# Causal latent attention with rotary keys, then shared and top-two routed experts

A Trainium2 kernel in raw Bass, and a series of changes to it. Each change is traced through the code, then its result is given.

`attention` computes causal latent attention for eight batches of 512 tokens and leaves normalised rows in the SBUF tensor `res`. `experts` first forms gate logits in eight groups of four token tiles, passed between PE, ACT and DVE through alternating PSUM banks, and then runs 31 tiles of 512 rows: four shared, 23 routed, four shared. While tile 0 runs, the steps of `route` on DVE, with `ranks` on PE and one exponential on ACT, choose two experts per token and compute `slot`, `owner_i` and `wt`. Weights are split by ACT into a high part (`w_hi`) and by DVE into a low part (`w_lo`), and GPSIMD scatters the rows to DRAM, counted by `sent`. Within each block, cross-engine order is kept by hand-written semaphore counts.

## The inputs

The reference program's inputs, by name, type and shape:

~~~text
L0_attn_x: float32 [8, 512, 256]
L0_attn_W_DQ: float32 [256, 64]
L0_attn_W_UQ: float32 [64, 256]
L0_attn_W_QR: float32 [64, 128]
L0_attn_W_DKV: float32 [256, 64]
L0_attn_W_UK: float32 [64, 256]
L0_attn_W_UV: float32 [64, 256]
L0_attn_W_KR: float32 [256, 8]
L0_attn_W_O: float32 [256, 256]
L0_ffn_gate_w: float32 [256, 8]
L0_ffn_gate_b: float32 [8]
L0_ffn_w1: float32 [8, 256, 1024]
L0_ffn_b1: float32 [8, 1024]
L0_ffn_w2: float32 [8, 1024, 256]
L0_ffn_b2: float32 [8, 256]
L0_ffn_ws1: float32 [256, 1024]
L0_ffn_bs1: float32 [1024]
L0_ffn_ws2: float32 [1024, 256]
L0_ffn_bs2: float32 [256]
~~~

## The kernel

This version passes the check below. Parts that the changes do not touch are left out, as marked.

~~~python
from contextlib import ExitStack
import numpy as np
import concourse.bass as bass
from concourse import mybir
F32 = mybir.dt.float32
F32R = mybir.dt.float32r
I32 = mybir.dt.int32
ALU = mybir.AluOpType
ACT = mybir.ActivationFunctionType
AX_X = mybir.AxisListType.X
P = 128
B, S, D = 8, 512, 256
T = B * S
NT = T // P
H, DH, DR = 16, 16, 8
LAT = 64
SLOT = 32
HG = P // SLOT
G = H // HG
KB = S // P
DC = D // P
SCALE = 1.0 / float(np.sqrt(np.float32(DH + DR)))
E, HID = 8, 1024
TOP = 2
TS = 512
TILES = TOP * T // TS + E - 1
SLOTS = TILES * TS
CLIP = 80.0
EPS = 1e-5
COLS = [S - P * j for j in range(KB)]
AT = [0, S, 2 * S, S + COLS[1]]
EW = sum(COLS)
SCORE_AT = [0, S, 3 * S - COLS[2], 2 * S]
SCORE_FROM = [0, P, 2 * P, 2 * P]
PARTS = 3
AHEAD = 3
def attention(nc, x, xT, w_down, w_q, w_kv, w_kr, w_o, rope, masks, res, slots_in):
    C_AT, KR_AT, FLIP_AT, KRB_AT, V_AT = 1, 2, 3, 3, 15
    QA_AT, QB_AT, KK_AT = {5: 0, 6: 1, 9: 2, 10: 3}, {5: 0, 6: 1, 9: 2, 10: 3}, {5: 0, 6: 1, 9: 2, 10: 3}
    HIGH_AT, LOW_AT = {7: (0,), 8: (1,), 14: (2, 3)}, {8: (0,), 9: (1,), 15: (2, 3)}
    O_AT = {13: 0, 14: 1}
    PLACE_AT = {0: 1, 1: 2, 2: 3}
    with ExitStack() as ctx:
        def sb(name, shape, dt=F32):
            return ctx.enter_context(nc.sbuf_tensor(name, shape, dt))
        def sem(name):
            return ctx.enter_context(nc.semaphore(name))
# ... lines 48 to 76 left out
        ps = ctx.enter_context(nc.psum_tensor("ps", [P, 8, S], F32))
        SC, PROJ, PV = 0, 3, 6
# ... lines 79 to 95 left out
        CONSTS = 10
        PICKED = HG * (DH + 1)
        STACK = 16 * HG * 2 * PARTS
        @block.sync
        def _(sp):
            def load_xt(b):
                sp.dma_start(xt[:, :, :], xT[:, :, bass.ds(b * S, S)]).then_inc(xt_in, 16)
            def stack(b, pair, first=False):
                last = G * b + 2 * pair + 1
                if not first:
# ... lines 106 to 114 left out
            def batch(b, load):
                if load:
                    sp.wait_ge(kr_ready, 2 * b + 4)
                    load_xt(b + 2)
                for pair in range(2):
                    stack(b + 1, pair)
# ... lines 121 to 134 left out
            for b in range(B):
                sp.dma_start(res[:, b * KB:(b + 1) * KB, :], x[:, b * KB:(b + 1) * KB, :]).then_inc(rows_in, 16)
            with sp.Fori(0, B - 2) as b:
                batch(b, True)
# ... lines 139 to 147 left out
        def _(pe):
            def latents(b):
                pe.wait_ge(xt_in, 16 * (b + 1))
                for k in range(DC):
                    mm = pe.matmul(ps[:, PROJ, :], wd[:, k, :], xt[:, k, :], start=k == 0, stop=k == DC - 1)
                mm.then_inc(c_ready, 1)
            def rotary_keys(b, r):
                for k in range(DC):
                    mm = pe.matmul(ps[:, PROJ + 1 + r, :], wkr[:, k, r, :], xt[:, k, :],
                                   start=k == 0, stop=k == DC - 1)
                mm.then_inc(kr_ready, 1)
            def values(b):
                pe.wait_ge(ct_done, b + 1)
                for t in range(KB):
                    mm = pe.matmul(ps[:, PROJ + 1 + t // 2, (t % 2) * D:(t % 2) * D + D], cT[LAT:P, t * P:(t + 1) * P],
                                   wkv[LAT:P, G * P:], start=True, stop=True)
                    if t % 2:
                        mm.then_inc(v_ready, 1)
            def queries(b, g):
                if g:
                    pe.wait_ge(q_read, G * b + g)
                pe.matmul(ps[:, PROJ, :], wq[:, g, 0, :], cT[0:LAT, :], start=True, stop=True).then_inc(q_ready, 1)
            def partners(b, g):
                if g:
                    pe.wait_ge(partners_read, G * b + g)
                pe.matmul(ps[:, PROJ + 1, :], wq[:, g, 1, :], cT[0:LAT, :], start=True, stop=True).then_inc(q_ready, 1)
            def keys(b, g):
                if g:
                    pe.wait_ge(k_read, G * b + g)
                pe.matmul(ps[:, PROJ + 2, :], wkv[LAT:P, g * P:(g + 1) * P], cT[LAT:P, :],
                          start=True, stop=True).then_inc(k_ready, 1)
            def scores(b, h, first=False):
                if h % (2 * HG) == 0:
                    pe.wait_ge(stacked, STACK * (2 * b + h // (2 * HG) + 1))
                for j in range(KB):
# ... lines 183 to 187 left out
                    if j % 2:
                        mm.then_inc(s_ready if j == 3 else s01_ready, 1)
            def weigh(b, h, first=False):
                g, i = h // HG, h % HG
                if i == 0:
# ... lines 193 to 200 left out
            def turn(b, g):
                pe.wait_ge(ot_done, G * b + g + 1)
                for t in range(KB):
                    mm = pe.matmul(ps[:, PV + g % 2, t * PICKED:(t + 1) * PICKED], ot[:, g % 2, t * P:(t + 1) * P],
                                   pick[:, 0:PICKED], start=True, stop=True)
                mm.then_inc(turned, 1)
            def flip(b):
                pe.wait_ge(normed, G * (b + 1))
                for c in range(DC):
                    for t in range(KB):
                        mm = pe.matmul(ps[:, PROJ + c, t * P:(t + 1) * P], onq[:, t, c * P:(c + 1) * P], ident[:, :],
                                       start=True, stop=True)
                    mm.then_inc(flipped, 1)
            def output(b, half):
                pe.wait_ge(on_done, DC * (b + 1))
                bank = PROJ + (0 if half else 2)
                for t in range(2 * half, 2 * half + 2):
                    for c in range(DC):
                        mm = pe.matmul(ps[:, bank, (t % 2) * D:(t % 2) * D + D], on[:, c, t * P:(t + 1) * P],
                                       wo[:, c, :], start=c == 0, stop=c == DC - 1)
                mm.then_inc(a_ready, 1)
            def batch(b, first=False, last=False):
                for h in range(H):
                    if h + AHEAD < H:
# ... lines 225 to 301 left out
        def _(act):
            def latents(b):
                act.wait_ge(c_ready, b + 1)
                act.activation(cT[:, :], ps[:, PROJ, :], ACT.Copy).then_inc(ct_done, 1)
            def values(b, first=False):
                for n in range(2):
                    if n == 0 and not first:
                        act.wait_ge(v_placed, G * b)
                    act.wait_ge(v_ready, 2 * b + n + 1)
                    act.activation(vnext[:, 2 * n:2 * n + 2, :, :],
                                   ps[:, PROJ + 1 + n, :].rearrange("p (t h d) -> p t h d", t=2, h=H),
                                   ACT.Copy).then_inc(v_done, 1)
            def place_values(b, g, first=False):
                if not first:
                    act.wait_ge(pv_done, H * (b - 1) + HG * (g + 1))
                act.wait_ge(v_done, 2 * b + 2)
                act.activation(v[:, :, HG * g:HG * (g + 1), 0:DH],
                               vnext[:, :, HG * g:HG * (g + 1), :], ACT.Copy).then_inc(v_placed, 1)
            def high_parts(b, g, first=False):
                n = G * b + g
                if g % 2 == 0 and not first:
                    act.wait_ge(stacked, STACK * (2 * b + g // 2))
                act.wait_ge(q_done, n + 1)
                act.activation(qhi[:, g % 2, :], qt[:, g % 2, :], ACT.Copy).then_inc(hi_done, 1)
                act.wait_ge(k_read, n + 1)
                act.activation(khi[:, g % 2, :], kt[:, g % 2, :], ACT.Copy).then_inc(hi_done, 1)
            def exps(b, h, first=False):
                act.wait_ge(s01_ready, H * b + h + 1)
                if not (first and h < 4):
                    act.wait_ge(pv_done, H * b + h - 3)
                act.activation(e[:, h % 4, 0:AT[2] - P], ps[:, SC:SC + 2, :].rearrange("p a s -> p (a s)")[:, 0:AT[2] - P],
                               ACT.Exp, scale=SCALE).then_inc(exp01_done, 1)
                act.wait_ge(s_ready, H * b + h + 1)
                act.activation(e[:, h % 4, AT[2] - P:EW], ps[:, SC + 2, P:], ACT.Exp, scale=SCALE).then_inc(exp_done, 1)
            def outputs(b, g, first=False):
                act.wait_ge(pv_done, H * b + HG * (g + 1))
                if not (first and g < 2):
                    act.wait_ge(turned, G * b + g - 1)
                act.activation(ot[:, g % 2, :], ps[:, PV + g % 2, :], ACT.Copy).then_inc(ot_done, 1)
            def flips(b):
                for c in range(DC):
                    act.wait_ge(flipped, DC * b + c + 1)
                    act.activation(on[:, c, :], ps[:, PROJ + c, :], ACT.Copy).then_inc(on_done, 1)
            def batch(b, first=False, last=False):
                for h in range(H):
                    if h + AHEAD < H:
# ... lines 348 to 381 left out
        @block.gpsimd
        def _(pool):
            def rotate(b, g):
                n = G * b + g
                pool.wait_ge(partners_read, n + 1)
                pool.tensor_tensor(qt[:, g % 2, :], qt[:, g % 2, :], sinpart[:, g % 2, :], ALU.add).then_inc(q_done, 1)
            def mask(b, h):
                pool.wait_ge(clip_done, H * b + h + 1)
                a = e[:, h % 4, 0:2 * S].rearrange("p (a s) -> p a s", a=2)[:, :, 0:P]
                c = e[:, h % 4, AT[3]:AT[2] + P].rearrange("p (a s) -> p a s", a=2)
                pool.tensor_tensor(a, a, causal[:, :, :], ALU.mult)
                pool.tensor_tensor(c, c, causal[:, :, :], ALU.mult).then_inc(mask_done, 1)
            def deviations(b):
                pool.wait_ge(var_done, b + 1)
                pool.tensor_tensor(rstd[:, :], var[:, :], minus_half[:, :], ALU.pow).then_inc(rstd_done, 1)
            def batch(b, first=False, last=False):
                for h in range(H):
                    if h + AHEAD < H:
                        mask(b, h + AHEAD)
                    elif not last:
                        mask(b + 1, h + AHEAD - H)
                    if h in QB_AT and not last:
                        rotate(b + 1, QB_AT[h])
                    if O_AT.get(h) == 1 and not first:
                        deviations(b - 1)
            pool.memset(v[:, :, :, DH:], 1.0).then_inc(ones_set, 1)
            pool.memset(minus_half[:, :], -0.5)
            pool.memset(zeros[:, :, :], 0.0).then_inc(zeros_set, 1)
            pool.wait_ge(consts_in, 16 * CONSTS)
            for g in range(2):
                rotate(0, g)
# ... lines 413 to 422 left out
        def _(dve):
            low, high = float(np.exp(-CLIP * SCALE)), float(np.exp(CLIP * SCALE))
            def rotary_keys(b, first=False):
                if not first:
                    dve.wait_ge(k_read, G * b)
                dve.wait_ge(kr_ready, 2 * b + 1)
                dve.tensor_tensor(kr[:, :], ps[:, PROJ + 1, :], cs[:, 0, :], ALU.mult).then_inc(kr_steps, 1)
            def rotary_keys_partners(b):
                dve.wait_ge(kr_ready, 2 * b + 2)
                dve.tensor_tensor(krsin[:, :], ps[:, PROJ + 2, :], cs[:, 1, :], ALU.mult).then_inc(kr_steps, 1)
                dve.wait_ge(kr_steps, 3 * b + 2)
                dve.tensor_tensor(kr[:, :], kr[:, :], krsin[:, :], ALU.add).then_inc(kr_steps, 1)
            def queries(b, g, first=False):
                n = G * b + g
                if not (first and g < 2):
                    dve.wait_ge(lo_done, 2 * n - 2)
                dve.wait_ge(q_ready, 2 * n + 1)
                dve.tensor_tensor(qt[:, g % 2, :], ps[:, PROJ, :], cs[:, 0, :], ALU.mult).then_inc(q_read, 1)
            def partners(b, g):
                dve.wait_ge(q_ready, 2 * (G * b + g) + 2)
                dve.tensor_tensor(sinpart[:, g % 2, :], ps[:, PROJ + 1, :], cs[:, 1, :], ALU.mult).then_inc(partners_read, 1)
            def keys(b, g):
                if g == 0:
                    dve.wait_ge(kr_steps, 3 * b + 3)
                dve.wait_ge(k_ready, G * b + g + 1)
                dve.tensor_tensor(kt[:, g % 2, :], ps[:, PROJ + 2, :], kr[:, :], ALU.add).then_inc(k_read, 1)
            def low_parts(b, g, first=False):
                n = G * b + g
                if g % 2 == 0 and not first:
# ... lines 452 to 456 left out
            def clip(b, h):
                dve.wait_ge(exp_done, H * b + h + 1)
                dve.tensor_scalar(e[:, h % 4, :], e[:, h % 4, :], high, low, ALU.min, ALU.max).then_inc(clip_done, 1)
            def normalise(b, g, first=False):
                n = G * b + g
                if g == 0 and not first:
# ... lines 463 to 480 left out
            def variance(b):
                dve.wait_ge(consts_in, 16 * CONSTS)
                dve.wait_ge(bn_done, KB * b + KB)
                for t in range(KB):
                    dve.bn_aggr(mv[:, t, :], bn[:, t, :]).then_inc(mv_done, 1)
                dve.wait_ge(mv_done, KB * (b + 1))
                dve.tensor_scalar(var[:, :], mv[:, :, 1], EPS, None, ALU.add).then_inc(var_done, 1)
            def layernorm(b):
                dve.wait_ge(rstd_done, b + 1)
                for t in range(KB):
                    dve.tensor_scalar(res[:, bass.ds(b * KB + t, 1), :].rearrange("p a d -> p (a d)"), row[:, t, :],
                                      mv[:, t, 0:1], rstd[:, t:t + 1], ALU.subtract, ALU.mult)
            def batch(b, first=False, last=False):
                for h in range(H):
                    if h + AHEAD < H:
# ... lines 496 to 547 left out
def experts(nc, res, slots_in, slots_out, w1, w2, b1, b2, gate_w, gate_b, masks, numbers, out):
    C = TS // P
    HC = HID // P
    HEAD = 4
    LAST = HEAD + TILES
    END = T // TS + TILES
    PIECE = DC * HID // HC * 2
    HALF = HC // 2
    RANKS = 4
    with ExitStack() as ctx:
        def sb(name, shape, dt=F32):
            return ctx.enter_context(nc.sbuf_tensor(name, shape, dt))
        def sem(name):
            return ctx.enter_context(nc.semaphore(name))
        w1raw, w2raw = sb("w1raw", [P, DC, HID]), sb("w2raw", [P, HC, D])
        w1hi, w1lo = sb("w1hi", [P, 2, DC, HID], F32R), sb("w1lo", [P, 2, DC, HID], F32R)
        w2hi, w2lo = sb("w2hi", [P, 2, HC, D], F32R), sb("w2lo", [P, 2, HC, D], F32R)
        bias1, bias2 = sb("bias1", [P, 2, HC]), sb("bias2", [P, 2, D])
        rows = sb("rows", [P, 2, C, D])
        xhi, xlo = sb("xhi", [P, 2, DC, TS], F32R), sb("xlo", [P, 2, DC, TS], F32R)
# ... lines 568 to 580 left out
        gap, den = sb("gap", [P, NT]), sb("den", [P, NT])
        wt = sb("wt", [P, TOP, NT])
        slotf, slot = sb("slotf", [P, TOP, NT]), sb("slot", [P, TOP, NT], I32)
        count, tiles_i, tiles_f = sb("count", [P, E]), sb("tiles_i", [P, E], I32), sb("tiles_f", [P, E])
        tiles_upto, base = sb("tiles_upto", [P, E]), sb("base", [P, E])
        passed, owner, owner_i = sb("passed", [P, TILES, E]), sb("owner", [P, TILES]), sb("owner_i", [P, TILES], I32)
        back = sb("back", [P, 4, TOP, D])
        bn, mv = sb("bn2", [P, 2, 6]), sb("mv2", [P, 2, 2])
        var, rstd, minus_half = sb("var2", [P, 2]), sb("rstd2", [P, 2]), sb("minus_half2", [P, 1])
        fin = sb("fin", [P, 4, D])
        ps = ctx.enter_context(nc.psum_tensor("ps2", [P, 8, 512], F32))
        consts_in, minus_set = sem("consts_in2"), sem("minus_set")
        gt_ready, gt_done, lg_ready, lg_done = sem("gt_ready"), sem("gt_done"), sem("lg_ready"), sem("lg_done")
        lt_ready, lt_done = sem("lt_ready"), sem("lt_done")
        route_step, gap_done, gap_exp, both_done, ranks_ready, slots_known = (
            sem("route_step"), sem("gap_done"), sem("gap_exp"), sem("both_done"), sem("ranks_ready"), sem("slots_known"))
        sent = [sem(f"sent{n}") for n in range(2)]
        GROUP = 16 * TOP * C
        w1_in, w2_in, b_in, x_in = sem("w1_in"), sem("w2_in"), sem("b_in"), sem("x_in2")
        w_hi, w_lo = sem("w_hi"), sem("w_lo")
        tr_ready, xhi_done, xlo_done = sem("tr_ready"), sem("xhi_done"), sem("xlo_done")
        m1_ready, gelu_done, hhi_done, h_done = sem("m1_ready"), sem("gelu_done"), sem("hhi_done"), sem("h_done")
        y_ready, ysum, y_done, y_out = sem("y_ready"), sem("ysum"), sem("y_done"), sem("y_out")
        back_in = [sem(f"back_in{n}") for n in range(4)]
        c_step, var_done, rstd_done, fin_done = sem("c_step"), sem("var_done2"), sem("rstd_done2"), sem("fin_done")
        fin_out = [sem(f"fin_out{n}") for n in range(4)]
        block = ctx.enter_context(nc.Block())
        CONSTS = 6
        def slots_tile(dram, at):
            return dram.rearrange("s d -> (s d)")[bass.ds(at, TS * D)].rearrange("(p c d) -> p c d", p=P, c=C)
        def is_shared(s):
            return s < HEAD or s >= LAST
        def tokens(s):
            n = (s if s < HEAD else s - TILES) * C
            return range(n, n + C)
        LAG = 4
        LASTS = END - LAST
        @block.sync
        def _(sp):
            def load_w1(src):
                sp.dma_start(w1raw[:, :, :], src).then_inc(w1_in, 16)
            def load_w2(src):
                sp.dma_start(w2raw[:, :, :], src).then_inc(w2_in, 16)
            def load_b(e, u):
                sp.dma_start(bias1[:, u, :], b1[bass.ds(e, 1)].rearrange("e p c -> p (e c)")).then_inc(b_in, 16)
                sp.dma_start(bias2[:, u, :], b2[bass.ds(e, 1), :].to_broadcast([P, D])).then_inc(b_in, 16)
            def w1_of(e):
                return w1[bass.ds(e, 1)].rearrange("e (k p) n -> p (e k) n", p=P)
            def w2_of(e):
                return w2[bass.ds(e, 1)].rearrange("e (c p) n -> p (e c) n", p=P)
# ... lines 631 to 636 left out
            load_b(E, 1)
            def prefetch(s, u, shared_next=False):
                r = s + 1 - HEAD
                at = r * TS * D if isinstance(r, int) else sp.snap(r * (TS * D))
                e = E if shared_next else sp.value_load(owner_i[0:1, bass.ds(r, 1)], min_val=0, max_val=E - 1)
                sp.wait_ge(w_lo, HC * r + HALF)
                load_w1(w1_of(e))
                if not shared_next:
                    sp.wait_ge(x_in, 16 * r)
                    sp.wait_ge(tr_ready, 2 * s)
                    sp.dma_start(rows[:, 1 - u, :, :], slots_tile(slots_in, at)).then_inc(x_in, 16)
                sp.wait_ge(w_lo, HC * r + HC)
                load_w2(w2_of(e))
                sp.wait_ge(y_done, s)
                sp.wait_ge(b_in, 32 * (r + 1))
                load_b(e, 1 - u)
                return r
            def store(s, u):
                r = s - HEAD
                at = r * TS * D if isinstance(r, int) else sp.snap(r * (TS * D))
                sp.wait_ge(y_out, 16 * r + 32)
                sp.wait_ge(y_done, s + 1)
                sp.dma_start(slots_tile(slots_out, at), ys[:, u, :, :]).then_inc(y_out, 16)
            sp.sem_inc(y_out, 32)
            sp.wait_ge(slots_known, 1)
            e = sp.value_load(owner_i[0:1, 0:1], min_val=0, max_val=E - 1)
            sp.wait_ge(w_lo, HALF)
            load_w1(w1_of(e))
            sp.wait_ge(w_lo, HC)
            load_w2(w2_of(e))
            sp.wait_ge(b_in, 32)
            load_b(e, 0)
            for n in range(2):
                sp.wait_ge(sent[n], GROUP * NT // C // 2)
            sp.dma_start(rows[:, 0, :, :], slots_tile(slots_in, 0)).then_inc(x_in, 16)
            prefetch(HEAD, 0)
            with sp.Fori(0, (TILES - 3) // 2) as i:
                for u in (1, 0):
                    s = HEAD + 2 * i + (1 if u else 2)
                    prefetch(s, u)
                    store(s - 1, 1 - u)
            prefetch(LAST - 2, 1)
            store(LAST - 3, 0)
# ... lines 680 to 688 left out
        def _(pe):
            pe.wait_ge(consts_in, 16 * CONSTS)
            Q = NT // C
            for q in range(Q + 2):
                if q < Q:
# ... lines 694 to 696 left out
                    for k in range(DC):
                        for c in range(C):
                            mm = pe.transpose(ps[:, 2 * u + k, c * P:(c + 1) * P],
                                              res[:, C * q + c, k * P:(k + 1) * P], ident[:, :])
                        mm.then_inc(gt_ready, 1)
                if 1 <= q <= Q:
# ... lines 703 to 717 left out
            def ranks():
                pe.wait_ge(both_done, 1)
                pe.matmul(ps[:, RANKS, 0:NT * E], before[:, :], both[:, :, :].rearrange("p t e -> p (t e)"),
                          start=True, stop=True)
                pe.matmul(ps[:, RANKS, NT * E:2 * NT * E], ones[:, :], both[:, :, :].rearrange("p t e -> p (t e)"),
                          start=True, stop=True).then_inc(ranks_ready, 1)
            def turn(s, u):
                if not is_shared_now:
                    pe.wait_ge(x_in, 16 * (s - HEAD + 1))
                for k in range(DC):
                    for c in range(C):
                        src = res[:, tokens(s)[c], :] if is_shared_now else rows[:, u, c, :]
                        mm = pe.transpose(ps[:, 6 + k, c * P:(c + 1) * P], src[:, k * P:(k + 1) * P], ident[:, :])
                    mm.then_inc(tr_ready, 1)
            def up(s, u, w, c, load=None):
                if c == 0:
                    pe.wait_ge(xhi_done, 2 * s + 2)
                    pe.wait_ge(xlo_done, 2 * s + 2)
                    if load is not None:
                        pe.wait_ge(w_lo, HC * load + HALF)
                cols = slice(c * P, (c + 1) * P)
                n = 0
# ... lines 740 to 743 left out
                mm.then_inc(m1_ready, 1)
            def down(s, u, w, c, load=None):
                if c == 0 and load is not None:
                    pe.wait_ge(w_lo, HC * load + HC)
                pe.wait_ge(h_done, HC * s + c + 1)
                for q in range(C):
                    to = ps[:, 2 + 2 * u + q // 2, (q % 2) * D:(q % 2) * D + D]
                    for n, (a, b) in enumerate(((hhi, w2hi), (hhi, w2lo), (hlo, w2hi))):
                        mm = pe.matmul(to, a[:, c % 2, q * P:(q + 1) * P], b[:, w, c, :],
                                       start=c == 0 and n == 0 and q % 2 == 0, stop=c == HC - 1 and n == 2,
                                       skip_group_check=True)
                if c == HC - 1:
                    mm.then_inc(y_ready, 1)
            def tile(s, u, w, load, nxt, routing=False):
                nonlocal is_shared_now
                for c in range(HC):
                    if c < HC - 1:
                        up(s, u, w, c + 1)
                    elif nxt:
                        up(s + 1, nxt[0], nxt[1], 0, nxt[2])
                    down(s, u, w, c, load)
                    if c == 3 and nxt:
                        is_shared_now = nxt[3]
                        turn(s + 1, nxt[0])
                    if c == 0 and routing:
                        ranks()
            is_shared_now = True
            pe.wait_ge(lg_done, Q)
            turn(0, 0)
            up(0, 0, 1, 0, 0)
            for s in range(HEAD):
                tile(s, s % 2, 1, 0, ((s + 1) % 2, 1, 0, True) if s < HEAD - 1 else (0, 0, 1, False), routing=s == 0)
            with pe.Fori(0, (TILES - 1) // 2) as i:
                for u in range(2):
                    s, load = HEAD + 2 * i + u, 2 * i + u + 1
                    tile(s, u, u, load, (1 - u, 1 - u, load + 1, False))
            tile(LAST - 1, 0, 0, TILES, (1, 1, TILES + 1, True))
            for s in range(LAST, END):
                tile(s, s % 2, 1, TILES + 1, ((s + 1) % 2, 1, TILES + 1, True) if s < END - 1 else None)
        def split(eng, load, w, c, lo):
            if c < HALF:
                k, cols = c // 2, slice((c % 2) * 512, (c % 2) * 512 + 512)
                raw, hi, low = w1raw[:, k, cols], w1hi[:, w, k, cols], w1lo[:, w, k, cols]
            else:
                n = 2 * (c - HALF)
                raw, hi, low = w2raw[:, n:n + 2, :], w2hi[:, w, n:n + 2, :], w2lo[:, w, n:n + 2, :]
            if lo:
                eng.wait_ge(w_hi, HC * load + c + 1)
                eng.tensor_tensor(low, raw, hi.bitcast(F32), ALU.subtract).then_inc(w_lo, 1)
            else:
                if c == 0:
                    eng.wait_ge(w1_in, 16 * (load + 1))
                if c == HALF:
                    eng.wait_ge(w2_in, 16 * (load + 1))
                eng.activation(hi, raw, ACT.Copy).then_inc(w_hi, 1)
        @block.scalar
        def _(act):
            Q = NT // C
            for q in range(Q + 1):
                if q < Q:
                    act.wait_ge(gt_ready, 2 * q + 2)
                    if q >= 2:
                        act.wait_ge(lt_ready, q - 1)
                    act.activation(yT[:, q % 2, 0, :], ps[:, 2 * (q % 2), :], ACT.Copy).then_inc(gt_done, 1)
                    act.activation(yT[:, q % 2, 1, :], ps[:, 2 * (q % 2) + 1, :], ACT.Copy).then_inc(gt_done, 1)
                if q >= 1:
                    act.wait_ge(lt_ready, q)
                    if q >= 3:
                        act.wait_ge(lg_ready, q - 2)
                    act.activation(lt[:, (q - 1) % 2, :], ps[0:E, 4 + (q - 1) % 2, :], ACT.Copy).then_inc(lt_done, 1)
                if q >= 4:
                    for c in range(2 * (q - 4), min(2 * (q - 3), HC)):
                        split(act, 0, 1, c, False)
            def turned(s, u):
                for k in range(DC):
                    act.wait_ge(tr_ready, 2 * s + k + 1)
                    act.activation(xhi[:, u, k, :], ps[:, 6 + k, :], ACT.Copy).then_inc(xhi_done, 1)
            def tile(s, u, w, nxt=None, load=None, routing=False):
                for c in range(HC):
                    act.wait_ge(m1_ready, HC * s + c + 1)
                    if c == 0:
                        act.wait_ge(b_in, 32 * bias_loads)
                    act.activation(h[:, c % 2, :], ps[:, c % 2, :], ACT.Gelu, bias=bias1[:, w, c:c + 1]).then_inc(gelu_done, 1)
                    if c == 4 and nxt:
                        turned(s + 1, 1 - u)
                    if c == 4 and routing:
                        act.wait_ge(gap_done, 1)
                        act.activation(gap[:, :], gap[:, :], ACT.Exp).then_inc(gap_exp, 1)
                    if load is not None:
                        if c == 0:
                            act.wait_ge(y_ready, s)
                        split(act, load[0], load[1], c, False)
            turned(0, 0)
            for s in range(HEAD):
                bias_loads = 1
                tile(s, s % 2, 1, True, (1, 0) if s == HEAD - 1 else None, routing=s == 0)
            with act.Fori(0, (TILES - 1) // 2) as i:
                for u in range(2):
# ... lines 842 to 847 left out
                tile(s, s % 2, 1, s < END - 1)
        @block.gpsimd
        def _(pool):
            pool.memset(minus_half[:, :], -0.5).then_inc(minus_set, 1)
            pool.wait_ge(minus_set, 1)
            pool.wait_ge(slots_known, 1)
            for t in range(NT):
                for n in range(TOP):
                    pool.indirect_dma_start(slots_in, bass.IndirectOffsetOnAxis(ap=slot[:, n, t:t + 1], axis=0),
                                            res[:, t, :], None).then_inc(sent[t // C % 2], 16)
                if t % C == C - 1 and t >= C:
                    pool.wait_ge(sent[(t // C - 1) % 2], GROUP * ((t // C - 1) // 2 + 1))
            def fetch(t):
                if t >= 4:
                    pool.wait_ge(c_step, 4 * (t - 4) + 2)
                for n in range(TOP):
                    pool.indirect_dma_start(back[:, t % 4, n, :], None, slots_out,
                                            bass.IndirectOffsetOnAxis(ap=slot[:, n, t:t + 1], axis=0)).then_inc(back_in[t % 4], 16)
            def root(t):
                pool.wait_ge(var_done, t + 1)
                pool.tensor_tensor(rstd[:, t % 2:t % 2 + 1], var[:, t % 2:t % 2 + 1], minus_half[:, :], ALU.pow).then_inc(rstd_done, 1)
            pool.wait_ge(y_out, 16 * TILES + 32)
            for t in range(NT + 4):
                if t < NT:
# ... lines 872 to 875 left out
        def _(dve):
            steps = 0
            def step(ins):
                nonlocal steps
                ins.then_inc(route_step, 1)
                steps += 1
                dve.wait_ge(route_step, steps)
            def over(ap, n):
                return ap.unsqueeze(2).to_broadcast([P, ap.shape[1], n])
            def across(ap, n):
                return ap.unsqueeze(1).to_broadcast([P, n, ap.shape[1]])
            dve.wait_ge(consts_in, 16 * CONSTS)
            for q in range(NT // C):
                dve.wait_ge(lg_ready, q + 1)
                dve.tensor_tensor(logits[:, C * q:C * (q + 1), :],
                                  ps[:, 6 + q % 2, 0:C * E].rearrange("p (c e) -> p c e", c=C),
                                  across(gb[:, :], C), ALU.add).then_inc(lg_done, 1)
                if q >= 4:
                    for c in range(2 * (q - 4), 2 * (q - 3)):
                        split(dve, 0, 1, c, True)
            rev = across(nums[:, 0:E], NT)
            def choose(values, top, into):
                step(dve.tensor_reduce(top[:, :], values[:, :, :], AX_X, ALU.max))
                step(dve.tensor_tensor(work[:, :, :], values[:, :, :], over(top[:, :], E), ALU.is_equal))
                step(dve.tensor_tensor(work[:, :, :], work[:, :, :], rev, ALU.mult))
                step(dve.tensor_reduce(pick[:, :], work[:, :, :], AX_X, ALU.max))
                step(dve.tensor_tensor(into[:, :, :], work[:, :, :], over(pick[:, :], E), ALU.is_equal))
            def route(c):
                if c == 0:
                    dve.wait_ge(lg_done, NT // C)
                    choose(logits, best, first)
                    step(dve.scalar_tensor_tensor(both[:, :, :], first[:, :, :], -3.0e38, logits[:, :, :], ALU.mult, ALU.add))
                    choose(both, next_best, second)
                    step(dve.tensor_tensor(gap[:, :], next_best[:, :], best[:, :], ALU.subtract))
                    dve.tensor_tensor(both[:, :, :], first[:, :, :], second[:, :, :], ALU.add).then_inc(both_done, 1)
                    dve.sem_inc(gap_done, 1)
                elif c == 2:
                    step(dve.memset(zero[:, :], 0.0))
                    dve.wait_ge(ranks_ready, 1)
                    step(dve.tensor_copy(total[:, :, :], ps[:, RANKS, NT * E:2 * NT * E].rearrange("p (t e) -> p e t", e=E)))
                    step(dve.tensor_tensor_scan(upto[:, :, :].rearrange("p e t -> p (e t)"), total[:, :, :].rearrange("p e t -> p (e t)"),
                                                zero[:, :], 0.0, ALU.add, ALU.add))
                    step(dve.tensor_tensor(total[:, :, :], upto[:, :, :], total[:, :, :], ALU.subtract))
                    step(dve.tensor_tensor(count[:, :], upto[:, :, NT - 1], total[:, :, 0], ALU.subtract))
                    step(dve.tensor_scalar(tiles_i[:, :], count[:, :], float(TS - 1), None, ALU.add))
                    step(dve.tensor_scalar(tiles_i[:, :], tiles_i[:, :], TS.bit_length() - 1, None, ALU.arith_shift_right))
                    step(dve.tensor_copy(tiles_f[:, :], tiles_i[:, :]))
                    step(dve.tensor_tensor_scan(tiles_upto[:, :], tiles_f[:, :], zero[:, 0:E], 0.0, ALU.add, ALU.add))
                    step(dve.tensor_tensor(base[:, :], tiles_upto[:, :], tiles_f[:, :], ALU.subtract))
                    step(dve.scalar_tensor_tensor(base[:, :], base[:, :], float(TS), total[:, :, 0], ALU.mult, ALU.subtract))
                    step(dve.tensor_tensor(total[:, :, :], total[:, :, :], over(base[:, :], NT), ALU.add))
                    step(dve.tensor_tensor(work[:, :, :], ps[:, RANKS, 0:NT * E].rearrange("p (t e) -> p t e", e=E),
                                           total[:, :, :].rearrange("p e t -> p t e"), ALU.add))
                elif c == 3:
                    for n, hot in enumerate((first, second)):
                        step(dve.tensor_tensor(hot[:, :, :], hot[:, :, :], work[:, :, :], ALU.mult))
                        step(dve.tensor_reduce(slotf[:, n, :], hot[:, :, :], AX_X, ALU.add))
                    step(dve.tensor_copy(slot[:, :, :], slotf[:, :, :]))
                    step(dve.tensor_tensor(passed[:, :, :], across(tiles_upto[:, :], TILES), over(nums[:, E:], E), ALU.is_le))
                    step(dve.tensor_reduce(owner[:, :], passed[:, :, :], AX_X, ALU.add))
                    dve.tensor_scalar(owner_i[:, :], owner[:, :], float(E - 1), None, ALU.min).then_inc(slots_known, 1)
                elif c == 6:
                    dve.wait_ge(gap_exp, 1)
                    step(dve.tensor_scalar(den[:, :], gap[:, :], 1.0, None, ALU.add))
                    step(dve.reciprocal(wt[:, 0, :], den[:, :]))
                    step(dve.tensor_tensor(wt[:, 1, :], gap[:, :], wt[:, 0, :], ALU.mult))
            def turned(s, u):
                for k in range(DC):
                    dve.wait_ge(xhi_done, 2 * s + k + 1)
                    dve.tensor_tensor(xlo[:, u, k, :], ps[:, 6 + k, :], xhi[:, u, k, :].bitcast(F32), ALU.subtract).then_inc(xlo_done, 1)
            def halve(s, c):
                dve.wait_ge(gelu_done, HC * s + c + 1)
                dve.tensor_copy(hhi[:, c % 2, :], h[:, c % 2, :]).then_inc(hhi_done, 1)
                dve.wait_ge(hhi_done, HC * s + c + 1)
                dve.tensor_tensor(hlo[:, c % 2, :], h[:, c % 2, :], hhi[:, c % 2, :].bitcast(F32), ALU.subtract).then_inc(h_done, 1)
            def add_shared(s, u):
                t = tokens(s)
                if s < HEAD:
                    dve.wait_ge(sent[s % 2], GROUP * (s // 2 + 1))
                dve.wait_ge(ysum, (s if s < HEAD else s - TILES) + 1)
                dve.tensor_tensor(res[:, t[0]:t[-1] + 1, :], res[:, t[0]:t[-1] + 1, :], ys[:, u, :, :], ALU.add).then_inc(y_done, 1)
            def collect(s, u, w):
                dve.wait_ge(y_ready, s + 1)
                if not is_shared_now:
                    dve.wait_ge(y_out, 16 * (s - HEAD) + 16)
                for a in range(2):
                    ins = dve.tensor_tensor(ys[:, u, 2 * a:2 * a + 2, :],
                                            ps[:, 2 + 2 * u + a, :].rearrange("p (c d) -> p c d", c=2),
                                            bias2[:, w, :].unsqueeze(1).to_broadcast([P, 2, D]), ALU.add)
                if not is_shared_now:
                    ins.then_inc(y_done, 1)
                else:
                    ins.then_inc(ysum, 1)
                    if s:
                        add_shared(s, u)
            done = 0
            def mix(t):
# ... lines 973 to 976 left out
                dve.wait_ge(back_in[g], 32 * (t // 4 + 1))
                for n in range(TOP):
                    dve.scalar_tensor_tensor(res[:, t, :], back[:, g, n, :], wt[:, n, t:t + 1], res[:, t, :],
                                             ALU.mult, ALU.add).then_inc(c_step, 1)
                    done += 1
                    dve.wait_ge(c_step, done)
                dve.bn_stats(bn[:, t % 2, :], res[:, t, :]).then_inc(c_step, 1)
                dve.wait_ge(c_step, done + 1)
                dve.bn_aggr(mv[:, t % 2, :], bn[:, t % 2, :]).then_inc(c_step, 1)
                done += 2
                dve.wait_ge(c_step, done)
                dve.tensor_scalar(var[:, t % 2:t % 2 + 1], mv[:, t % 2, 1:2], EPS, None, ALU.add).then_inc(var_done, 1)
            def finish(t):
                dve.wait_ge(rstd_done, t + 1)
                if t >= 4:
                    dve.wait_ge(fin_out[t % 4], 16 * (t // 4))
                dve.tensor_scalar(fin[:, t % 4, :], res[:, t, :], mv[:, t % 2, 0:1], rstd[:, t % 2:t % 2 + 1],
                                  ALU.subtract, ALU.mult).then_inc(fin_done, 1)
            def combine(n):
                if 0 <= n < NT:
                    mix(n)
                if 0 <= n - 1 < NT:
                    finish(n - 1)
            def tile(s, u, w, nxt=True, load=None, at=None, first_tiles=False):
                for c in range(HC):
                    if c < HC - 1:
# ... lines 1003 to 1074 left out
def build(nc, x, xT, w_down, w_q, w_kv, w_kr, w_o, w1, w2, b1, b2, gate_w, gate_b, rope, masks, numbers, out):
    slots_in = nc.dram_tensor("slots_in", (SLOTS, D), F32, kind="Internal").ap()
    slots_out = nc.dram_tensor("slots_out", (SLOTS, D), F32, kind="Internal").ap()
    with nc.sbuf_tensor("res", [P, NT, D], F32) as res:
        attention(nc, x, xT, w_down, w_q, w_kv, w_kr, w_o, rope, masks, res, slots_in)
        experts(nc, res, slots_in, slots_out, w1, w2, b1, b2, gate_w, gate_b, masks, numbers, out)
_INS = ["x", "xT", "w_down", "w_q", "w_kv", "w_kr", "w_o", "w1", "w2", "b1", "b2", "gate_w", "gate_b",
        "rope", "masks", "numbers"]
def kernel(L0_attn_x, L0_attn_W_DQ, L0_attn_W_UQ, L0_attn_W_QR, L0_attn_W_DKV, L0_attn_W_UK, L0_attn_W_UV,
# ... lines 1084 to 1097 left out
    aps = [nc.dram_tensor(n, v.shape, mybir.dt.from_np(v.dtype), kind="ExternalInput").ap() for n, v in arrays.items()]
    out = nc.dram_tensor("out", (T, D), F32, kind="ExternalOutput").ap()
# ... lines 1100 to 1103 left out
~~~

## The check

Each version is built for the chip and then run in the instruction-level simulator with its race detector on. The run must end, and the outputs must be finite and agree with the reference within bounds. A version can fail by a data race (a PSUM bank conflict among them), a semaphore race, a deadlock, NaN or inf, wrong values, a read of memory that it has not written, or a refusal by the build. The simulator fills memory that was never written with NaN and refuses most reads of bytes that still belong to an earlier tile.

## Change 1, to the kernel above

~~~diff
--- before.py
+++ after.py
@@ -811,9 +811,8 @@
                     if q >= 3:
                         act.wait_ge(lg_ready, q - 2)
                     act.activation(lt[:, (q - 1) % 2, :], ps[0:E, 4 + (q - 1) % 2, :], ACT.Copy).then_inc(lt_done, 1)
-                if q >= 4:
-                    for c in range(2 * (q - 4), min(2 * (q - 3), HC)):
-                        split(act, 0, 1, c, False)
+            for c in range(HC):
+                split(act, 0, 1, c, False)
             def turned(s, u):
                 for k in range(DC):
                     act.wait_ge(tr_ready, 2 * s + k + 1)
~~~

ACT's high splits of the first weight load leave the pipelined logits loop and run together after it, while DVE's low splits stay inside its own logits loop. Two things are to be checked: whether ACT can finish its loop while DVE waits on `w_hi` in the low splits, and whether every low split still follows the high split of its own chunk.

ACT's loop waits on `gt_ready`, `lt_ready` and `lg_ready`, the counts of PE's stages; its last trip, q = 8, asks for `lt_ready` 8 and `lg_ready` 6. DVE first waits on `w_hi` at q = 4, behind `.then_inc(lg_done, 1)`, so groups 0 to 4 are read and `lg_done` stands at 5. Logits alternate between banks 6 and 7 (`ps[:, 6 + q % 2, 0:C * E]`): group 5 reuses the bank of group 3, group 6 that of group 4. Six groups need four reads and a seventh needs five, which DVE has made, so ACT leaves its loop.

A low split waits `eng.wait_ge(w_hi, HC * load + c + 1)`, which is c + 1 for load 0. ACT issues chunks 0 to 7 in order, one `w_hi` increment on each activation. The Trainium skill's page "PSUM — Partial Sum Buffer" states that ScalarE's queue is strict FIFO and that such increments fire on completion. Count c + 1 therefore means that chunk c is written. DVE's trips 4 to 7 take chunks 0 to 7, each behind its own count.

Verdict: it passes the check.

Result: the version passed the check.

## Change 2, to the kernel above

~~~diff
--- before.py
+++ after.py
@@ -926,7 +926,7 @@
                     step(dve.tensor_tensor(total[:, :, :], total[:, :, :], over(base[:, :], NT), ALU.add))
                     step(dve.tensor_tensor(work[:, :, :], ps[:, RANKS, 0:NT * E].rearrange("p (t e) -> p t e", e=E),
                                            total[:, :, :].rearrange("p e t -> p t e"), ALU.add))
-                elif c == 3:
+                elif c == 7:
                     for n, hot in enumerate((first, second)):
                         step(dve.tensor_tensor(hot[:, :, :], hot[:, :, :], work[:, :, :], ALU.mult))
                         step(dve.tensor_reduce(slotf[:, n, :], hot[:, :, :], AX_X, ALU.add))
@@ -934,7 +934,6 @@
                     step(dve.tensor_tensor(passed[:, :, :], across(tiles_upto[:, :], TILES), over(nums[:, E:], E), ALU.is_le))
                     step(dve.tensor_reduce(owner[:, :], passed[:, :, :], AX_X, ALU.add))
                     dve.tensor_scalar(owner_i[:, :], owner[:, :], float(E - 1), None, ALU.min).then_inc(slots_known, 1)
-                elif c == 6:
                     dve.wait_ge(gap_exp, 1)
                     step(dve.tensor_scalar(den[:, :], gap[:, :], 1.0, None, ALU.add))
                     step(dve.reciprocal(wt[:, 0, :], den[:, :]))
~~~

The routing step that fills `slot` and `owner_i` moves from `c == 3` to `c == 7`, and the step that computes `wt` joins it there. Two things are to be checked: whether `slots_known` is still raised before DVE first waits on `sent`, and whether `work`, `first`, `second` and `tiles_upto` keep their values until `c == 7`.

`add_shared` holds DVE's waits on `sent`, and `collect` calls it only under `if s:`, so `collect(0)` has none. The add for tile 0 also waits for `ysum` 1, which `collect(0)` raises after `y_ready` 1; PE raises that behind `h_done` 8, the last chunk of tile 0. `collect(1)` needs `h_done` 16. The step at `c == 7` belongs to tile 0's last chunk and raises `slots_known` to 1. GPSIMD then scatters with waits on `sent` alone, so `sent[0]` reaches GROUP = 128 with no further help from DVE.

Inside `route`, `choose` writes `first` and `second` at `c == 0`; the `c == 2` step scans `tiles_upto` and writes `work` in its last line. Values 3 to 6 now match no branch, so `c == 7` reads what `c == 2` left. The joined `dve.wait_ge(gap_exp, 1)` is met by ACT at its `c == 4`, which needs `gap_done` from `c == 0`, `m1_ready` 5 and, through `turned`, `tr_ready` 4. PE issues that `turn` last of these, after `down` of chunk 3, which needs `h_done` 4.

Verdict: it passes the check.

Result: the version passed the check.

## Change 3, on top of change 2

~~~diff
--- before.py
+++ after.py
@@ -594,8 +594,7 @@
         lt_ready, lt_done = sem("lt_ready"), sem("lt_done")
         route_step, gap_done, gap_exp, both_done, ranks_ready, slots_known = (
             sem("route_step"), sem("gap_done"), sem("gap_exp"), sem("both_done"), sem("ranks_ready"), sem("slots_known"))
-        sent = [sem(f"sent{n}") for n in range(2)]
-        GROUP = 16 * TOP * C
+        sent = sem("sent")
         w1_in, w2_in, b_in, x_in = sem("w1_in"), sem("w2_in"), sem("b_in"), sem("x_in2")
         w_hi, w_lo = sem("w_hi"), sem("w_lo")
         tr_ready, xhi_done, xlo_done = sem("tr_ready"), sem("xhi_done"), sem("xlo_done")
@@ -666,8 +665,7 @@
             load_w2(w2_of(e))
             sp.wait_ge(b_in, 32)
             load_b(e, 0)
-            for n in range(2):
-                sp.wait_ge(sent[n], GROUP * NT // C // 2)
+            sp.wait_ge(sent, 16 * TOP * NT)
             sp.dma_start(rows[:, 0, :, :], slots_tile(slots_in, 0)).then_inc(x_in, 16)
             prefetch(HEAD, 0)
             with sp.Fori(0, (TILES - 3) // 2) as i:
@@ -765,7 +763,7 @@
                     if c == 3 and nxt:
                         is_shared_now = nxt[3]
                         turn(s + 1, nxt[0])
-                    if c == 0 and routing:
+                    if c == 3 and routing:
                         ranks()
             is_shared_now = True
             pe.wait_ge(lg_done, Q)
@@ -826,7 +824,7 @@
                     act.activation(h[:, c % 2, :], ps[:, c % 2, :], ACT.Gelu, bias=bias1[:, w, c:c + 1]).then_inc(gelu_done, 1)
                     if c == 4 and nxt:
                         turned(s + 1, 1 - u)
-                    if c == 4 and routing:
+                    if c == 5 and routing:
                         act.wait_ge(gap_done, 1)
                         act.activation(gap[:, :], gap[:, :], ACT.Exp).then_inc(gap_exp, 1)
                     if load is not None:
@@ -854,9 +852,9 @@
             for t in range(NT):
                 for n in range(TOP):
                     pool.indirect_dma_start(slots_in, bass.IndirectOffsetOnAxis(ap=slot[:, n, t:t + 1], axis=0),
-                                            res[:, t, :], None).then_inc(sent[t // C % 2], 16)
-                if t % C == C - 1 and t >= C:
-                    pool.wait_ge(sent[(t // C - 1) % 2], GROUP * ((t // C - 1) // 2 + 1))
+                                            res[:, t, :], None).then_inc(sent, 16)
+                if t % C == C - 1:
+                    pool.wait_ge(sent, 16 * TOP * (t + 1))
             def fetch(t):
                 if t >= 4:
                     pool.wait_ge(c_step, 4 * (t - 4) + 2)
@@ -890,9 +888,6 @@
                 dve.tensor_tensor(logits[:, C * q:C * (q + 1), :],
                                   ps[:, 6 + q % 2, 0:C * E].rearrange("p (c e) -> p c e", c=C),
                                   across(gb[:, :], C), ALU.add).then_inc(lg_done, 1)
-                if q >= 4:
-                    for c in range(2 * (q - 4), 2 * (q - 3)):
-                        split(dve, 0, 1, c, True)
             rev = across(nums[:, 0:E], NT)
             def choose(values, top, into):
                 step(dve.tensor_reduce(top[:, :], values[:, :, :], AX_X, ALU.max))
@@ -905,11 +900,12 @@
                     dve.wait_ge(lg_done, NT // C)
                     choose(logits, best, first)
                     step(dve.scalar_tensor_tensor(both[:, :, :], first[:, :, :], -3.0e38, logits[:, :, :], ALU.mult, ALU.add))
+                elif c == 1:
                     choose(both, next_best, second)
                     step(dve.tensor_tensor(gap[:, :], next_best[:, :], best[:, :], ALU.subtract))
                     dve.tensor_tensor(both[:, :, :], first[:, :, :], second[:, :, :], ALU.add).then_inc(both_done, 1)
                     dve.sem_inc(gap_done, 1)
-                elif c == 2:
+                elif c == 5:
                     step(dve.memset(zero[:, :], 0.0))
                     dve.wait_ge(ranks_ready, 1)
                     step(dve.tensor_copy(total[:, :, :], ps[:, RANKS, NT * E:2 * NT * E].rearrange("p (t e) -> p e t", e=E)))
@@ -938,6 +934,8 @@
                     step(dve.tensor_scalar(den[:, :], gap[:, :], 1.0, None, ALU.add))
                     step(dve.reciprocal(wt[:, 0, :], den[:, :]))
                     step(dve.tensor_tensor(wt[:, 1, :], gap[:, :], wt[:, 0, :], ALU.mult))
+            for c in range(HC):
+                split(dve, 0, 1, c, True)
             def turned(s, u):
                 for k in range(DC):
                     dve.wait_ge(xhi_done, 2 * s + k + 1)
@@ -950,7 +948,7 @@
             def add_shared(s, u):
                 t = tokens(s)
                 if s < HEAD:
-                    dve.wait_ge(sent[s % 2], GROUP * (s // 2 + 1))
+                    dve.wait_ge(sent, 16 * TOP * C * (s + 1))
                 dve.wait_ge(ysum, (s if s < HEAD else s - TILES) + 1)
                 dve.tensor_tensor(res[:, t[0]:t[-1] + 1, :], res[:, t[0]:t[-1] + 1, :], ys[:, u, :, :], ALU.add).then_inc(y_done, 1)
             def collect(s, u, w):
~~~

One semaphore replaces the two `sent` semaphores, `ranks` and the routing steps move to other values of `c`, and DVE's first low splits follow its logits loop. Two things are to be checked: whether each threshold on `sent` proves that the scatters it covers have landed, and whether the waits on `both_done`, `ranks_ready` and `gap_done` can all be met in each engine's new order.

GPSIMD issues eight scatters per group of C = 4 token tiles, each adding 16, and after each group runs `pool.wait_ge(sent, 16 * TOP * (t + 1))`, that is 128, 256 and on to 1024. The Trainium skill's page "DMA: Bandwidth & Descriptors" warns that a later DMA's early increments can fill a shared count. Here group n + 1 is not issued until all 128(n + 1) increments have arrived, so none can. `add_shared` waits for 128(s + 1), exactly groups 0 to s, and SP for 16 × 2 × 32 = 1024, all eight groups.

DVE raises `both_done` and `gap_done` at `c == 1`; the `gap` subtraction is inside `step`, so it is complete by then. PE reaches `ranks` at c = 3 after `down` of chunk 3, which needs `h_done` 4, chunks that lie below DVE's `ranks_ready` wait at `c == 5`. ACT waits for `gap_done` at c = 5 after `m1_ready` 6, which PE issues at c = 4, and its `gap_exp` is wanted only at `c == 7`. Each of these waits is met from a smaller c, and the low splits wait for `w_hi` alone, which ACT raises without them, so no circle closes.

Verdict: it passes the check.

Result: the version passed the check.

## Change 4, on top of change 3

~~~diff
--- before.py
+++ after.py
@@ -809,9 +809,8 @@
                     if q >= 3:
                         act.wait_ge(lg_ready, q - 2)
                     act.activation(lt[:, (q - 1) % 2, :], ps[0:E, 4 + (q - 1) % 2, :], ACT.Copy).then_inc(lt_done, 1)
-                if q >= 4:
-                    for c in range(2 * (q - 4), min(2 * (q - 3), HC)):
-                        split(act, 0, 1, c, False)
+            for c in range(HC):
+                split(act, 0, 1, c, False)
             def turned(s, u):
                 for k in range(DC):
                     act.wait_ge(tr_ready, 2 * s + k + 1)
@@ -916,6 +915,7 @@
                     step(dve.tensor_scalar(tiles_i[:, :], count[:, :], float(TS - 1), None, ALU.add))
                     step(dve.tensor_scalar(tiles_i[:, :], tiles_i[:, :], TS.bit_length() - 1, None, ALU.arith_shift_right))
                     step(dve.tensor_copy(tiles_f[:, :], tiles_i[:, :]))
+                elif c == 6:
                     step(dve.tensor_tensor_scan(tiles_upto[:, :], tiles_f[:, :], zero[:, 0:E], 0.0, ALU.add, ALU.add))
                     step(dve.tensor_tensor(base[:, :], tiles_upto[:, :], tiles_f[:, :], ALU.subtract))
                     step(dve.scalar_tensor_tensor(base[:, :], base[:, :], float(TS), total[:, :, 0], ALU.mult, ALU.subtract))
~~~

ACT's first high splits move behind its logits loop, and the second half of the `c == 5` routing step becomes a step at `c == 6`. Two things are to be checked: whether bank `RANKS` keeps its counts until the `c == 6` step has read them into `work`, and whether ACT can leave its loop without needing anything DVE does after waiting on `w_hi`.

`ranks` fills all 512 columns of bank RANKS = 4. In `down` the target bank is `2 + 2 * u + q // 2`: tile 0, with u = 0, accumulates in banks 2 and 3, and tile 1, with u = 1, in banks 4 and 5. PE's first write there waits `pe.wait_ge(h_done, HC * s + c + 1)`, which is 9, the halving of tile 1's first chunk. The read into `work` belongs to chunk 6 of tile 0 and sits inside `step`, which makes DVE wait for its completion before issuing more. The bank is read before it is overwritten. The steps also run in the order 5, 6, 7, so `tiles_f` and `total` precede their readers, and `work` and `tiles_upto` precede `c == 7`.

ACT's loop waits on `gt_ready`, `lt_ready` and `lg_ready`. DVE's logits loop, in the version it starts from, waits only for `lg_ready` and raises `lg_done` to 8; its low splits stand behind that loop. All eight logits groups are thus read without any `w_hi`. ACT ends its loop, raises `w_hi` from 0 to 8, and DVE's splits follow.

Verdict: it passes the check.

Result: the version passed the check.

## Change 5, to the kernel above

~~~diff
--- before.py
+++ after.py
@@ -920,6 +920,7 @@
                     step(dve.tensor_scalar(tiles_i[:, :], count[:, :], float(TS - 1), None, ALU.add))
                     step(dve.tensor_scalar(tiles_i[:, :], tiles_i[:, :], TS.bit_length() - 1, None, ALU.arith_shift_right))
                     step(dve.tensor_copy(tiles_f[:, :], tiles_i[:, :]))
+                elif c == 6:
                     step(dve.tensor_tensor_scan(tiles_upto[:, :], tiles_f[:, :], zero[:, 0:E], 0.0, ALU.add, ALU.add))
                     step(dve.tensor_tensor(base[:, :], tiles_upto[:, :], tiles_f[:, :], ALU.subtract))
                     step(dve.scalar_tensor_tensor(base[:, :], base[:, :], float(TS), total[:, :, 0], ALU.mult, ALU.subtract))
~~~

A new `elif c == 6` line cuts the `c == 2` routing step in two, so that its instructions from the `tiles_upto` scan onward belong to `c == 6`. Two things are to be checked: whether `work` and `tiles_upto` are computed before the `c == 3` step reads them, and whether the branch that computes `wt` is still reached.

`route` is one `if`/`elif` chain, now tested in the order 0, 2, 6, 3, 6. The scan that fills `tiles_upto` and the line that writes slot numbers into `work` stand under the first `c == 6`, while c counts upward in `for c in range(HC):`. The step for 3 therefore runs before the one for 6. At `c == 3` DVE multiplies `first` and `second` by `work`, which `choose` wrote at `c == 0`; that read is allowed, but it gives wrong `slotf` and `slot`. The line filling `passed` then reads `across(tiles_upto[:, :], TILES)`. Nothing has been written to `tiles_upto`, and SBUF here was used by `attention`, whose `ExitStack` has closed. The simulator refuses this read.

The branch computing `wt` is a second `elif c == 6` in the same chain and can never be taken, so `wt` would stay unwritten. That fault is met later: `wt` is wanted in `mix`, for rows that GPSIMD fetches after `pool.wait_ge(y_out, 16 * TILES + 32)`. The wrong `slot` is used only after `slots_known`, which is raised behind the refused read.

Verdict: it reads memory that it has not written, or goes out of bounds.

Result: the version read memory that it had not written, or went out of bounds.

~~~text
RuntimeError: Attempt to read data for sbuf tensor tiles_upto (id: 85) accessed memory that's potentially conflicting with
  - e (line 45, 
~~~
